# A change to a kernel

A Trainium2 kernel in raw Bass. Each change is traced through the code before it is run; then its result is given, and at the end why.

## The inputs

From the reference program:

~~~python
kernel_name = 'mk_perceiver_d4_seqx_r4_7c42d2'
~~~

The reference program's inputs, by name, type and shape:

~~~text
x: float32 [16, 64, 256]
ctx_512: float32 [16, 1601, 128]
L0_xattn_ln1_g: float32 [256]
L0_xattn_ln1_b: float32 [256]
L0_xattn_ln2_g: float32 [256]
L0_xattn_ln2_b: float32 [256]
L0_xattn_a1_wq: float32 [16, 256, 32]
L0_xattn_a1_wk: float32 [16, 256, 32]
L0_xattn_a1_wv: float32 [16, 256, 32]
L0_xattn_a1_li1_w: float32 [512, 256]
L0_xattn_a1_li1_b: float32 [256]
L0_xattn_a1_lnx_g: float32 [256]
L0_xattn_a1_lnx_b: float32 [256]
L0_xattn_a1_lny_g: float32 [256]
L0_xattn_a1_lny_b: float32 [256]
L0_xattn_a1_ln3_g: float32 [256]
L0_xattn_a1_ln3_b: float32 [256]
L0_xattn_a1_li2_w: float32 [256, 1024]
L0_xattn_a1_li2_b: float32 [1024]
L0_xattn_a1_li3_w: float32 [1024, 256]
L0_xattn_a1_li3_b: float32 [256]
L0_xattn_a2_wq: float32 [16, 256, 32]
L0_xattn_a2_wk: float32 [16, 128, 32]
L0_xattn_a2_wv: float32 [16, 128, 32]
L0_xattn_a2_li1_w: float32 [512, 256]
L0_xattn_a2_li1_b: float32 [256]
L0_xattn_a2_lnx_g: float32 [256]
L0_xattn_a2_lnx_b: float32 [256]
L0_xattn_a2_lny_g: float32 [128]
L0_xattn_a2_lny_b: float32 [128]
L0_xattn_a2_ln3_g: float32 [256]
L0_xattn_a2_ln3_b: float32 [256]
L0_xattn_a2_li2_w: float32 [256, 1024]
L0_xattn_a2_li2_b: float32 [1024]
L0_xattn_a2_li3_w: float32 [1024, 256]
L0_xattn_a2_li3_b: float32 [256]
L0_attn_Wq: float32 [256, 256]
L0_attn_Wk: float32 [256, 256]
L0_attn_Wv: float32 [256, 256]
L0_attn_Wo: float32 [256, 256]
L0_attn_lq1: float32 [16]
L0_attn_lk1: float32 [16]
L0_attn_lq2: float32 [16]
L0_attn_lk2: float32 [16]
L0_attn_ln_g: float32 [32]
L0_attn_ln_b: float32 [32]
L0_ffn_router_W: float32 [256, 8]
L0_ffn_router_b: float32 [8]
L0_ffn_ln_g: float32 [8, 256]
L0_ffn_ln_b: float32 [8, 256]
L0_ffn_W1: float32 [8, 256, 1024]
L0_ffn_b1: float32 [8, 1024]
L0_ffn_W2: float32 [8, 1024, 256]
L0_ffn_b2: float32 [8, 256]
L1_xattn_Wq: float32 [256, 256]
L1_xattn_bq: float32 [256]
L1_xattn_Wk: float32 [128, 256]
L1_xattn_bk: float32 [256]
L1_xattn_Wv: float32 [128, 256]
L1_xattn_bv: float32 [256]
L1_xattn_Wo: float32 [256, 256]
L1_xattn_bo: float32 [256]
L1_attn_norm_w: float32 [256]
L1_attn_norm_b: float32 [256]
L1_attn_W_in: float32 [256, 512]
L1_attn_W_gate: float32 [256, 512]
L1_attn_W_dt: float32 [512, 512]
L1_attn_b_dt: float32 [512]
L1_attn_W_B: float32 [512, 16]
L1_attn_W_C: float32 [512, 16]
L1_attn_A_log: float32 [512, 16]
L1_attn_W_out: float32 [512, 256]
L1_ffn_router_w: float32 [8, 256]
L1_ffn_w1_w: float32 [8, 1024, 256]
L1_ffn_w1_b: float32 [8, 1024]
L1_ffn_w2_w: float32 [8, 256, 1024]
L1_ffn_w2_b: float32 [8, 256]
L1_ffn_wg_w: float32 [8, 1024, 256]
L1_ffn_wg_b: float32 [8, 1024]
L2_xattn_Wq: float32 [256, 256]
L2_xattn_bq: float32 [256]
L2_xattn_Wk: float32 [128, 256]
L2_xattn_bk: float32 [256]
L2_xattn_Wv: float32 [128, 256]
L2_xattn_bv: float32 [256]
L2_attn_key_w: float32 [256, 256]
L2_attn_key_b: float32 [256]
L2_attn_vq_w: float32 [512, 256]
L2_attn_out_w: float32 [256, 256]
L2_attn_out_b: float32 [256]
L2_ffn_W_gate: float32 [256, 8]
L2_ffn_W1: float32 [8, 256, 1024]
L2_ffn_b1: float32 [8, 1024]
L2_ffn_W2: float32 [8, 1024, 256]
L2_ffn_b2: float32 [8, 256]
L3_xattn_Wq: float32 [256, 256]
L3_xattn_Wkv: float32 [512, 128]
L3_xattn_Wo: float32 [256, 256]
L3_attn_ln_gamma: float32 [256]
L3_attn_ln_beta: float32 [256]
L3_attn_w_qkv: float32 [256, 3072]
L3_attn_w_out: float32 [1024, 256]
L3_attn_b_out: float32 [256]
L3_ffn_router_prob: float32 [4, 512, 4]
L3_ffn_norm_w: float32 [256]
L3_ffn_norm_b: float32 [256]
L3_ffn_q_w: float32 [256, 256]
L3_ffn_q_b: float32 [256]
L3_ffn_k_w: float32 [256, 256]
L3_ffn_k_b: float32 [256]
L3_ffn_v_w: float32 [256, 256]
L3_ffn_v_b: float32 [256]
L3_ffn_o_w: float32 [256, 256]
L3_ffn_o_b: float32 [256]
~~~

## The kernel

This version passes the check below. Parts that the changes do not touch are left out, as marked.

~~~python
from contextlib import ExitStack
import concourse.bass as bass
from concourse import mybir
LAYERS = (0, 1, 2, 3, 4, 5, 6, 7, 8, 9, 10, 11)
F32 = mybir.dt.float32
F32R = mybir.dt.float32r
U32 = mybir.dt.uint32
ALU = mybir.AluOpType
ACT = mybir.ActivationFunctionType
AX_X = mybir.AxisListType.X
P = 128
BATCH, SEQ, DIM = 16, 64, 256
TOKENS = BATCH * SEQ
TILES = TOKENS // P
HALVES = TOKENS // 512
DC = DIM // P
KEYS, CDIM = 1601, 128
KT = -(-KEYS // P)
# ... lines 19 to 21 left out
BANKS = 8
# ... lines 23 to 25 left out
        self.sem = sem
        self.past = 0
    def at(self, n):
        return n + self.past
    def passed(self, n):
        self.past += n
class Core:
# ... lines 33 to 36 left out
        self.PS = hold.enter_context(nc.psum_tensor("PS", [P, BANKS, 512], F32))
        self.X = self.sb(hold, "residual", [P, TILES, DIM])
        self.ident = self.sb(hold, "ident", [P, P])
        self.ones_row = self.sb(hold, "ones_row", [1, P])
    def sb(self, own, name, shape, dtype=F32):
        self.serial += 1
        return own.enter_context(self.nc.sbuf_tensor(f"{name}_{self.serial}", shape, dtype))
    def semaphores(self, name, n):
        return [self.semaphore(f"{name}_{u}") for u in range(n)]
    def semaphore(self, name):
        if name not in self.known:
            self.known[name] = Count(self.hold.enter_context(self.nc.semaphore(name)))
        return self.known[name]
class Weights(dict):
    loads = ()
def weights(core, own, pre="", **shapes):
# ... lines 53 to 55 left out
    for name, shape in shapes.items():
# ... lines 57 to 68 left out
        def _(sp):
            for dst, src, landed in loads:
                sp.dma_start(dst, src).then_inc(landed.sem, 16)
# ... lines 72 to 74 left out
def normalize(core, src, dst, gain=None, shift=None, loads=(), clear=None, turned=None):
    nc, PS = core.nc, core.PS
    step, var_ready, dev_ready = core.semaphore("norm_step"), core.semaphore("variance_ready"), core.semaphore("deviation_ready")
    cleared, stats_done, inverted = core.semaphore("zero_ready"), core.semaphore("norm_stats"), core.semaphore("deviation_inverted")
    tile_halves = [range(h * TILES // HALVES, (h + 1) * TILES // HALVES) for h in range(HALVES)]
    ready, by_act, by_dve = core.semaphore("fill_ready"), core.semaphore("fill_taken_act"), core.semaphore("fill_taken_dve")
    fills = 0
    if turned is not None:
        to, to_gain, to_shift = turned
# ... lines 84 to 90 left out
    with ExitStack() as own:
# ... lines 92 to 95 left out
        with nc.Block() as block:
# ... lines 97 to 99 left out
                def _(pool):
                    nc.gpsimd.memset(clear[:], 0.0).then_inc(cleared.sem, 1)
                    pool.wait_ge(cleared.sem, cleared.at(1))
            @block.vector
            def _(dve):
# ... lines 105 to 115 left out
                for h, tiles in enumerate(tile_halves):
                    at = slice(tiles[0], tiles[-1] + 1)
                    dve.wait_ge(dev_ready.sem, dev_ready.at(h + 1))
                    nc.vector.reciprocal(rstd[:, at], rstd[:, at]).then_inc(inverted.sem, 1)
                    dve.wait_ge(inverted.sem, inverted.at(h + 1))
                    for t in tiles:
                        if gain is None:
                            nc.vector.tensor_scalar(dst[:, t, :], src[:, t, :], moments[:, t, 0:1], rstd[:, t:t + 1],
                                                    ALU.subtract, ALU.mult).then_inc(step.sem, 1)
                        else:
                            nc.vector.scalar_tensor_tensor(dst[:, t, :], src[:, t, :], moments[:, t, 0:1], gain[:],
                                                           ALU.subtract, ALU.mult).then_inc(step.sem, 1)
# ... lines 128 to 154 left out
            def _(act):
# ... lines 156 to 162 left out
                for f in act_fills:
                    c, out, bank = place(f)
                    act.wait_ge(ready.sem, ready.at(f + 1))
                    nc.scalar.activation(out, bank, ACT.Identity,
                                         bias=0.0 if to_gain is None else to_shift[:, c:c + 1],
                                         scale=1.0 if to_gain is None else to_gain[:, c:c + 1]).then_inc(by_act.sem, 1)
# ... lines 169 to 179 left out
    def _(act):
        wait_weights(core, act)
        for f in range(0, fills, 2):
            act.wait_ge(ready.sem, ready.at(f + 1))
            act_op(f).then_inc(by_act.sem, 1)
    @block.vector
    def _(dve):
        wait_weights(core, dve)
        for f in range(1, fills, 2):
            dve.wait_ge(ready.sem, ready.at(f + 1))
            dve_op(f).then_inc(by_dve.sem, 1)
# ... lines 191 to 194 left out
def turn(core, src, chunks, dst, gain=None, shift=None):
    nc, PS = core.nc, core.PS
    ready, by_act, by_dve = core.semaphore("fill_ready"), core.semaphore("fill_taken_act"), core.semaphore("fill_taken_dve")
# ... lines 198 to 201 left out
    def act_op(f):
        c, out, bank = place(f)
        return nc.scalar.activation(out, bank, ACT.Identity,
                                    bias=0.0 if shift is None else shift[:, c:c + 1],
                                    scale=1.0 if gain is None else gain[:, c:c + 1])
    def dve_op(f):
        c, out, bank = place(f)
# ... lines 209 to 212 left out
    with nc.Block() as block:
        @block.tensor
        def _(pe):
            for f in range(fills):
                c, half = f // HALVES, f % HALVES
                wait_bank(pe, f, by_act, by_dve)
                for j in range(4):
                    last = nc.tensor.transpose(PS[:, f % BANKS, j * P:(j + 1) * P],
                                               src[:, half * 4 + j, c * P:(c + 1) * P], core.ident[:])
                last.then_inc(ready.sem, 1)
# ... lines 223 to 226 left out
def linear_turned(core, src, w, dst, bias=None, func=ACT.Identity, rows=P, stores=()):
    nc, PS = core.nc, core.PS
    ready, by_act, by_dve = core.semaphore("fill_ready"), core.semaphore("fill_taken_act"), core.semaphore("fill_taken_dve")
    kc = src.shape[1]
    fills = dst.shape[1] * HALVES
# ... lines 232 to 236 left out
        m, out, bank = place(f)
        return nc.scalar.activation(out, bank, func, bias=0.0 if bias is None else bias[:, m:m + 1])
    def dve_op(f):
        m, out, bank = place(f)
# ... lines 241 to 263 left out
            def _(act):
                wait_weights(core, act)
                for f in range(fills):
                    act.wait_ge(ready.sem, ready.at(f + 1))
                    act_op(f).then_inc(by_act.sem, 1)
# ... lines 269 to 274 left out
def linear_rows(core, src, w, dst, bias=None, base=None):
    nc, PS = core.nc, core.PS
    ready, taken = core.semaphore("rows_ready"), core.semaphore("rows_taken")
    kc, n_all = src.shape[1], dst.shape[2]
    cuts = [(n, min(512, n_all - n)) for n in range(0, n_all, 512)]
    fills = [(t, n, k) for t in range(TILES) for n, k in cuts]
    with nc.Block() as block:
# ... lines 282 to 291 left out
                    last = nc.tensor.matmul(out, src[:, c, t * P:(t + 1) * P], w[:, c, n:n + k],
                                            start=(c == 0 and bias is None), stop=(c == kc - 1))
                last.then_inc(ready.sem, 1)
        @block.vector
        def _(dve):
            for f, (t, n, k) in enumerate(fills):
                dve.wait_ge(ready.sem, ready.at(f + 1))
                if base is None:
                    ins = nc.vector.tensor_copy(dst[:, t, n:n + k], PS[:, f % BANKS, 0:k])
                else:
                    ins = nc.vector.tensor_tensor(dst[:, t, n:n + k], PS[:, f % BANKS, 0:k], base[:, t, n:n + k],
                                                  ALU.add)
                ins.then_inc(taken.sem, 1)
    ready.passed(len(fills))
    taken.passed(len(fills))
def vector_steps(core, steps):
    nc, step = core.nc, core.semaphore("vector_step")
    with nc.Block() as block:
        @block.vector
        def _(dve):
            wait_weights(core, dve)
            for n, run in enumerate(steps):
                if n:
                    dve.wait_ge(step.sem, step.at(n))
                run().then_inc(step.sem, 1)
    step.passed(len(steps))
def add(core, dst, a, b):
# ... lines 319 to 485 stand in the diff
    stored.passed(16 * len(pairs))
    if pairs:
        @block.sync
        def _(sp):
            for dst, src in pairs:
                sp.dma_start(dst, src).then_inc(stored.sem, 16)
            sp.wait_ge(stored.sem, whole)
def store(core, pairs):
    with core.nc.Block() as block:
        start_stores(core, block, pairs)
PRODUCTS = ((0, 0), (0, 1), (1, 0))
class ContextRoom:
    def __init__(self, core, own, y_bufs, chunks, blocks, spare=()):
        self.y = [core.sb(own, "context_rows", [P, KT, CDIM]) for _ in range(y_bufs - len(spare))] + list(spare)
        self.landed = core.semaphores("context_landed", y_bufs)
        self.blocks = blocks
        self.q_tile = core.sb(own, "q_tile", [P, 2, chunks, blocks * SEQ])
        self.loads = [load for slot in range(y_bufs) for load in self.rows(core, slot, slot)]
    def rows(self, core, b, slot):
        context, t = core.dram["ctx_512"], self.y[slot]
        return [(t[:, 0:KT - 1, :], context[bass.ds(b, 1), 0:(KT - 1) * P, :].rearrange("a (k p) c -> p (a k) c", p=P),
                 self.landed[slot]),
                (t[0:KLAST, KT - 1, :], context[bass.ds(b, 1), (KT - 1) * P:KEYS, :].rearrange("a p c -> p (a c)"),
                 self.landed[slot])]
def context_attention(core, room, qT, queries, q_fills, q_cols, norm, gain, wv_of, sums, pairs, heads_in, per_group, unroll,
                      scale, d_out):
    nc, PS = core.nc, core.PS
    y, y_bufs, y_landed, q_tile, blocks = room.y, len(room.y), room.landed, room.q_tile, room.blocks
# ... lines 514 to 517 left out
    q_staged = core.semaphores("tile_staged", 2)
    s_ready, m_ready, e_done = core.semaphore("scores_ready"), core.semaphore("max_ready"), core.semaphore("exps_ready")
    turned, t_act, t_dve = core.semaphore("squares_turned"), core.semaphore("lead_taken"), core.semaphore("rest_taken")
    y_lead, y_split, y_begun = core.semaphore("context_lead"), core.semaphore("context_split"), core.semaphore("split_begun")
    o_ready, o_taken = core.semaphore("weighted_ready"), core.semaphore("weighted_taken")
    f_ready, f_taken, step = core.semaphore("out_ready"), core.semaphore("out_taken"), core.semaphore("softmax_step")
    sum_done, inv_done = core.semaphore("row_sum_ready"), core.semaphore("row_scale_ready")
    turns = BATCH // unroll
    steps_all = BATCH * pairs
    per_turn = unroll * pairs
    groups_all = steps_all // per_group
    groups_batch = pairs // per_group
    groups = unroll * groups_batch
    wide = per_group * P
    even = KEYS + KEYS % 2
    halves = (slice(0, 1024), slice(1024, KEYS))
    ahead = q_fills + 4
    per_step = ahead // pairs
    ring = 2 if per_step == 1 else 3
    kept = 2 if per_step == 1 else 4
    parts = [list(range(KT))[KT * n // per_group:KT * (n + 1) // per_group] for n in range(per_group)]
    S = PS[:, 0:4, :].rearrange("p b n -> p (b n)")
    O_ps = PS[:, 7, 0:wide]
# ... lines 541 to 544 left out
    with ExitStack() as own:
        yp = [core.sb(own, "context_part", [P, kept, KT, CDIM], F32R) for _ in range(2)]
        yT = [core.sb(own, "context_turned", [P, 2, even], F32R) for _ in range(2)]
        qs = [core.sb(own, "queries", [P, 2, pairs * P], F32R) for _ in range(2)]
        probs = core.sb(own, "probs", [P, 2, KEYS])
        probsT = [core.sb(own, "probs_turned", [P, 2, KT, wide], F32R) for _ in range(2)]
        OT = core.sb(own, "weighted", [P, 2, wide])
# ... lines 552 to 556 left out
        top = core.sb(own, "row_max", [P, 2, 2])
        bias = core.sb(own, "minus_max", [P, 2])
        total = core.sb(own, "row_sum", [P, per_turn, 2])
        warm = core.sb(own, "warm", [1, 1])
        inverse = core.sb(own, "row_scale", [P, 4, per_group])
        def brings(it, local):
            return not (isinstance(it, int) and it == turns - 1 and local >= per_turn - pairs)
        def fill_number(it, local, at):
            n = it * per_turn + local
            if isinstance(n, int) and n == 0:
                return ahead + at - 2
            missing = max(0, local - (per_turn - pairs)) if isinstance(it, int) and it == turns - 1 else 0
# ... lines 569 to 573 left out
        def place(it, local, at):
            return fill_number(it if isinstance(it, int) else 2, local, at) % ring
# ... lines 576 to 617 left out
        def act_bring(act, e, b, number, bank):
            (lead, _), fill, factor = brought(e, b, bank)
            act.wait_ge(turned.sem, turned.at(number + 1))
            if factor is None:
                nc.scalar.copy(lead, fill).then_inc(t_act.sem, 1)
            else:
                nc.scalar.activation(lead, fill, ACT.Identity, scale=factor[:, 0:1]).then_inc(t_act.sem, 1)
        def dve_bring(dve, e, b, number, bank):
            (lead, rest), fill, factor = brought(e, b, bank)
            dve.wait_ge(t_act.sem, t_act.at(number + 1))
            if factor is None:
                nc.vector.tensor_tensor(rest, fill, lead, ALU.subtract).then_inc(t_dve.sem, 1)
            else:
                nc.vector.scalar_tensor_tensor(rest, fill, factor[:, 0:1], lead, ALU.mult,
                                               ALU.subtract).then_inc(t_dve.sem, 1)
# ... lines 633 to 642 left out
        def pe_scores(pe, it, local, first):
# ... lines 644 to 647 left out
            for half in range(2):
# ... lines 649 to 657 left out
                last.then_inc(s_ready.sem, 1)
# ... lines 659 to 667 left out
        def pe_weighted(pe, it, local, blocks):
# ... lines 669 to 672 left out
            if blocks[0] == 0:
                pe.wait_ge(t_dve.sem, t_dve.at(turn_number(it, local - 1, 3) + 3))
                pe.wait_ge(y_split.sem, y_split.at(it * unroll + back // pairs + 1))
                pe.wait_ge(o_taken.sem, o_taken.at(it * groups + back // per_group + 1))
# ... lines 677 to 681 left out
            if blocks[-1] == KT - 1:
                last.then_inc(o_ready.sem, 1)
        def pe_out(pe, it, local):
# ... lines 685 to 687 left out
            pe.wait_ge(o_taken.sem, o_taken.at(g + 2))
# ... lines 689 to 699 left out
        def act_turn(act, it, local, half):
            for j in (2 * half, 2 * half + 1):
                out, bank = turned_part(0, it, local, j)
                act.wait_ge(turned.sem, turned.at(turn_number(it, local, j) + 1))
                nc.scalar.copy(out, bank).then_inc(t_act.sem, 1)
        def act_exp(act, it, local, half):
# ... lines 706 to 708 left out
            nc.scalar.activation(probs[:, local % 2, cols], S[:, cols], ACT.Exp, bias=bias[:, local % 2:local % 2 + 1],
                                 scale=scale, accum_out=total[:, local, half:half + 1]).then_inc(e_done.sem, 1)
# ... lines 711 to 717 left out
        def dve_stats(dve, b, part):
            slot, n = landed_slot(b), b[0] * unroll + b[1]
            ks = stats_parts[part]
# ... lines 721 to 843 left out
        def split_rows(pool, it, u):
            b, slot, v = (it, u), landed_slot((it, u)), u % kept
            cuts = ((slice(0, P), slice(0, KT - 1)), (slice(0, KLAST), slice(KT - 1, KT)))
            if norm:
# ... lines 848 to 851 left out
                wide = [(y[slot][r, k, :], moments[r, k, 0:1], rstd[r, k].unsqueeze(2), [r.stop, k.stop - k.start, CDIM])
# ... lines 853 to 867 left out
            for n, (r, k) in enumerate(cuts):
                ins = nc.gpsimd.tensor_tensor(yp[1][r, v, k, :], y[slot][r, k, :], yp[0][r, v, k, :], ALU.subtract)
# ... lines 870 to 883 left out
            def _(pool):
                for u in range(unroll):
                    split_rows(pool, 0, u)
                with pool.Fori(1, turns) as it:
                    for u in range(unroll):
                        split_rows(pool, it, u)
            @block.tensor
            def _(pe):
                wait_weights(core, pe)
                run(pe, pe_step, pe_bring)
            @block.scalar
            def _(act):
                wait_weights(core, act)
                nc.scalar.activation(warm[:], core.ident[0:1, 0:1], ACT.Exp)
                run(act, act_step, act_bring)
# ... lines 899 to 944 left out
def turn_sums(core, sums, pairs, d, dst, shift, loads=()):
    nc, PS = core.nc, core.PS
    ready, by_act, by_dve = core.semaphore("fill_ready"), core.semaphore("fill_taken_act"), core.semaphore("fill_taken_dve")
    chunks = pairs * d // P
    flat = sums[:].rearrange("p b h d -> p b (h d)")
# ... lines 950 to 954 left out
        bank = PS[:, f % BANKS, :].rearrange("p (b a s) -> p b a s", b=4, a=2)[:, :, half, :]
# ... lines 956 to 970 left out
        def _(act):
            wait_weights(core, act)
            for f in range(0, fills, 2):
                act.wait_ge(ready.sem, ready.at(f + 1))
                for half in range(2):
                    out, bank, bias = place(f, half)
                    nc.scalar.activation(out, bank, ACT.Identity, bias=bias).then_inc(by_act.sem, 1)
        @block.vector
        def _(dve):
            wait_weights(core, dve)
            for f in range(1, fills, 2):
                dve.wait_ge(ready.sem, ready.at(f + 1))
                for half in range(2):
                    out, bank, bias = place(f, half)
                    nc.vector.tensor_scalar(out, bank, bias, None, ALU.add).then_inc(by_dve.sem, 1)
    for s in (ready, by_act, by_dve):
        s.passed(fills)
def mlp(core, pre, rows, extra=[]):
# ... lines 989 to 995 left out
        normalize(core, rows, hat, loads=w.loads + extra, turned=(hatT, w["ln3_g"], w["ln3_b"]))
        linear_turned(core, hatT, w["li2_w"], inner, w["li2_b"], ACT.Gelu)
        linear_rows(core, inner, w["li3_w"], rows, w["li3_b"], rows)
def l0_xattn(core):
    X, nc = core.X, core.nc
    with ExitStack() as layer:
# ... lines 1002 to 1006 left out
        for a, heads, d in (("a1", 16, 32), ("a2", 16, 32)):
            inner = heads * d
            pre = f"L0_xattn_{a}_"
            with ExitStack() as own:
# ... lines 1011 to 1019 left out
                if a == "a1":
                    R = core.sb(own, "r", [P, TILES, DIM])
                    with ExitStack() as work:
                        hat = core.sb(work, "hat", [P, TILES, DIM])
                        normT = core.sb(work, "norm_turned", [P, DC, TOKENS])
                        qT = core.sb(work, "qT", [P, inner // P, TOKENS])
                        kT = core.sb(work, "kT", [P, inner // P, TOKENS])
# ... lines 1027 to 1041 left out
                        sums = core.sb(work, "sums", [P, BATCH, heads // 2, d])
                        vb = core.sb(work, "v_bias", [P, inner // P])
                        wv = core.sb(work, "wv_scaled", [P, inner])
                        qT = core.sb(work, "qT", [P, inner // P, TOKENS])
# ... lines 1046 to 1070 left out
    nc, PS = core.nc, core.PS
    ready, step = core.semaphore("rows_ready"), core.semaphore("vector_step")
# ... lines 1073 to 1075 left out
        def _(pe):
            wait_weights(core, pe)
            for k in range(chunks):
                last = nc.tensor.matmul(PS[:, k, 0:1], wv[:, 0, k * P:(k + 1) * P], shift[:, 0:1], start=True, stop=True)
            last.then_inc(ready.sem, 1)
        @block.vector
        def _(dve):
            wait_weights(core, dve)
            nc.vector.tensor_scalar(scaled[:], wv[:, 0, :], gain[:, 0:1], None, ALU.mult).then_inc(step.sem, 1)
            dve.wait_ge(ready.sem, ready.at(1))
            nc.vector.tensor_copy(bias[:], PS[:, 0:chunks, 0]).then_inc(step.sem, 1)
# ... lines 1087 to 1090 left out
    heads, d, dv, pad = 8, 16, 32, 32
# ... lines 1092 to 1097 left out
        qT = core.sb(own, "qT", [P, 4, TOKENS])
        kT = core.sb(own, "kT", [P, 4, TOKENS])
        V = core.sb(own, "v", [P, TILES, DIM])
        O = core.sb(own, "o", [P, TILES, DIM])
        lam = core.sb(own, "lam", [P, 4])
        normalize(core, X, U, loads=w.loads, turned=(uT, None, None))
# ... lines 1104 to 1117 left out
        rows = TILES * heads
# ... lines 1119 to 1140 left out
    nc, step = core.nc, core.semaphore("scalar_step")
    with nc.Block() as block:
        @block.scalar
        def _(act):
            wait_weights(core, act)
            run().then_inc(step.sem, 1)
    step.passed(1)
def top_two(core, own, scores, iota):
    nc, step = core.nc, core.semaphore("vector_step")
# ... lines 1150 to 1174 left out
def gate_bias(core, gates, b2, acc, bank, xT=None):
    nc, PS = core.nc, core.PS
    ready, taken, rows_ready, rows_taken = (core.semaphore("fill_ready"), core.semaphore("fill_taken_act"),
                                            core.semaphore("rows_ready"), core.semaphore("rows_taken"))
    up_lead, w_lead = core.semaphore("up_weight_lead"), core.semaphore("weight_lead")
# ... lines 1180 to 1194 left out
            def _(pool):
                for n, k in enumerate(bank.up_names):
                    pool.wait_ge(up_lead.sem, up_lead.at(n + 1))
                    bank.rest(nc.gpsimd, k)
# ... lines 1199 to 1228 left out
    def __init__(self, core, own, w1, w2, b1, wm=None, bm=None, gain=None, shift=None):
        self.core, self.source = core, {"up": w1, "down": w2}
# ... lines 1231 to 1234 left out
        self.parts = {k: [core.sb(own, "part_" + k, sizes[k], F32R) for _ in range(2)] for k in self.source}
# ... lines 1236 to 1256 left out
def experts(core, bank, xT, gates, acc, func):
    nc, PS = core.nc, core.PS
    FC = 4 * DC
    mult, affine = bank.bm is not None, bank.gain is not None
    b1s, bms, gs, ss = bank.b1, bank.bm, bank.gain, bank.shift
    up_names, h, split = bank.up_names, bank.h, bank.split
    begun, act_begun, w_lead = core.semaphore("split_begun"), core.semaphore("hidden_begun"), core.semaphore("weight_lead")
# ... lines 1264 to 1282 left out
            def _(sp):
                with sp.Fori(1, EXPERTS) as e:
                    for k in bank.source:
                        sp.wait_ge(split[k].sem, split[k].at(e))
                        bank.load(sp, k, e)
# ... lines 1288 to 1433 left out
    def __init__(self, core, own, pre, up, down, b1, second=None, b_second=None, gain=None, shift=None):
# ... lines 1435 to 1450 left out
def routed_experts(core, bank, rows, first, second, share, b2, iota, func, skip=None):
    nc, PS, X = core.nc, core.PS, core.X
# ... lines 1453 to 1455 left out
    mult, affine = "second" in bank.w, "gain" in bank.col
    up_names = ("up", "second") if mult else ("up",)
    x_bank, y_bank, small_bank = 4, 5, 7
    step, ones_made, counted, prefix = (core.semaphore("vector_step"), core.semaphore("ones_made"), core.semaphore("counted"),
                                        core.semaphore("prefix_ready"))
# ... lines 1461 to 1470 left out
    y_ready, y_moved, summed = core.semaphore("down_ready"), core.semaphore("down_taken"), core.semaphore("gathered_added")
# ... lines 1472 to 1475 left out
        both = core.sb(own, "both", [P, TILES, EXPERTS])
# ... lines 1477 to 1483 left out
        pos = core.sb(own, "positions", [P, TILES, EXPERTS])
# ... lines 1485 to 1500 left out
        flat = lambda t: t[:].rearrange("p a b -> p (a b)")
# ... lines 1502 to 1543 left out
                def then(ins):
                    done[0] += 1
                    ins.then_inc(step.sem, 1)
                    dve.wait_ge(step.sem, step.at(done[0]))
# ... lines 1548 to 1740 left out
        bank = RoutedExperts(core, own, "L0_ffn_", "W1", "W2", "b1", gain="ln_g", shift="ln_b")
# ... lines 1742 to 1764 left out
        bank = RoutedExperts(core, own, "L1_ffn_", "wg_w", "w2_w", "wg_b", "w1_w", "w1_b")
        bank.filled.passed(bank.fills)
        U = core.sb(own, "u", [P, TILES, DIM])
        probs = core.sb(own, "probs", [P, TILES, EXPERTS])
        top = core.sb(own, "top", [P, TILES])
# ... lines 1770 to 1779 left out
    wide = lambda a: a[:].unsqueeze(2).broadcast_to([P, TILES, EXPERTS])
# ... lines 1781 to 1794 left out
        bank = Experts(core, own, d["L2_ffn_W1"], d["L2_ffn_W2"], d["L2_ffn_b1"])
# ... lines 1796 to 1801 left out
        top = core.sb(own, "top", [P, TILES])
        normalize(core, X, U, loads=w.loads + bank.loads, turned=(uT, None, None))
# ... lines 1804 to 1859 left out
    nc, PS = core.nc, core.PS
# ... lines 1861 to 1863 left out
    ident, mask = core.ident, made.head_mask
# ... lines 1865 to 1887 left out
        def _(act):
            act.wait_ge(constants_made.sem, constants_made.at(2 * DC + 2 if biased else 1))
            for f in range(fills):
                c, out, bank = place(f, 0)
                act.wait_ge(ready.sem, ready.at(f + 1))
                nc.scalar.activation(out, bank, ACT.Identity, bias=made.bq[:, c, 0:1] if biased else 0.0,
                                     scale=mask[:, 0:1]).then_inc(by_act.sem, 1)
# ... lines 1895 to 1948 left out
    nc, PS = core.nc, core.PS
    heads, d, groups = 16, 16, 4
    wide = d + 1
    keys_of = [min(P, KEYS - k * P) for k in range(KT)]
    turns = (KT + 1) // 2
    total = BATCH * turns
# ... lines 1955 to 1959 left out
    s_ready, max_done = core.semaphore("scores_ready"), core.semaphore("block_max_ready")
    top_ready, m_ready = core.semaphore("max_ready"), core.semaphore("shift_ready")
    side_ready, side_act, side_dve = core.semaphore("side_ready"), core.semaphore("side_taken_act"), core.semaphore("side_taken_dve")
    av_done, o_taken = core.semaphore("weighted_ready"), core.semaphore("weighted_taken")
    norm_done = core.semaphore("out_taken")
    filled, cleared, inverted = core.semaphore("constants_ready"), core.semaphore("wo_cleared"), core.semaphore("row_scale_ready")
# ... lines 1966 to 2016 left out
        kT = core.sb(own, "keys_turned", [P, 2, DC, KEYS])
        V = core.sb(own, "values", [P, 2, KT, heads, wide])
        probs = core.sb(own, "probs_turned", [P, ring, groups, 2, DC, P])
        part = core.sb(own, "block_max", [P, 2, DC, groups, 4])
        M = core.sb(own, "row_max", [P, groups, 32])
        shift = core.sb(own, "minus_max", [P, 2, DC, P], F32R)
        ones = core.sb(own, "ones_wide", [P, P], F32R)
        O = core.sb(own, "weighted", [P, 2, 4 * SEQ])
        inverse = core.sb(own, "row_scale", [P, 2, 4 * SEQ])
# ... lines 2026 to 2048 left out
            def _(pool):
                nc.gpsimd.memset(wo[:], 0.0).then_inc(cleared.sem, 1)
                nc.gpsimd.memset(M[:], 0.0).then_inc(filled.sem, 1)
                nc.gpsimd.memset(ones[:].bitcast(F32), 1.0).then_inc(filled.sem, 1)
                nc.gpsimd.memset(V[:, :, :, :, d:wide], 1.0).then_inc(filled.sem, 1)
# ... lines 2054 to 2097 left out
                            last = nc.tensor.matmul(PS[:, bank_of("scores", t + s_lead, i), n * cols:(n + 1) * cols], Q[rows, c, b, :],
                                                    kT[rows, b % 2, c, lo:lo + cols], start=True, stop=True)
# ... lines 2100 to 2108 left out
                        nc.tensor.matmul(PS[:, bank_of("turned", t, i), 0:many * 2 * P].rearrange("p (k s) -> p k s", k=many), ones[rows, :],
                                         shift[rows, b % 2].rearrange("p c s -> p (c s)").unsqueeze(1).broadcast_to([32, many, 2 * P]),
                                         start=True, stop=False, skip_group_check=True)
# ... lines 2112 to 2117 left out
                                last = nc.tensor.matmul(PS[0:kk, bank_of("turned", t, i), at:at + P],
                                                        kT[rows, b % 2, c, kt * P:kt * P + kk], Q[rows, c, b, :],
                                                        start=False, stop=True, skip_group_check=True)
# ... lines 2121 to 2330 left out
            def _(sp):
                for i in range(slots, TILES):
                    sp.wait_ge(o_ready.sem, o_ready.at(i - slots + 1))
                    for dst, src, there in room.loads_of(core, i):
                        sp.dma_start(dst, src).then_inc(there.sem, 16)
            @block.gpsimd
            def _(pool):
                wait_weights(core, pool)
                nc.gpsimd.tensor_tensor(X[:], X[:], bv[:].unsqueeze(1).broadcast_to([P, TILES, DIM]), ALU.add).then_inc(biased.sem, 1)
# ... lines 2340 to 2535 left out
        def _(sp):
            sp.wait_ge(bc_taken.sem, bc_taken.at(bc_fills))
            sp.dma_start(core.dram["bc_turned"], bcT[:, 0, :]).then_inc(bc_stored.sem, 16)
            sp.wait_ge(bc_stored.sem, bc_stored.at(16))
# ... lines 2540 to 2565 left out
        def _(dve):
            for f in range(bc_fills):
                dve.wait_ge(ready.sem, ready.at(f + 1))
                nc.vector.tensor_copy(bcT[:, 0, cols(f)], PS[0:n_bc, f, :]).then_inc(bc_taken.sem, 1)
            dve.wait_ge(soft.sem, soft.at(4))
            for n, run in enumerate(steps):
                if n:
                    dve.wait_ge(step.sem, step.at(n))
                run().then_inc(step.sem, 1)
# ... lines 2575 to 2619 left out
            def _(act):
                nc.scalar.activation(warm[:], core.ident[0:1, 0:1], ACT.Exp)
                for n, (h, s, c) in enumerate(items):
                    if n >= 2:
                        act.wait_ge(h_ready.sem, h_ready.at(n - 1))
                    nc.scalar.activation(decay_bank(n), dt[:, c, cols(h)], ACT.Exp,
                                         scale=A[:, c, s:s + 1]).then_inc(decay_ready.sem, 1)
# ... lines 2627 to 2682 left out
            def _(pe):
                for n, (h, s, c) in enumerate(items):
                    pe.wait_ge(*taken(n))
                    if h and s == 0 and c == 0:
                        pe.wait_ge(y_taken.sem, y_taken.at(h))
                    nc.tensor.matmul(PS[:, c, :], core.ident[:], prod[:, n % prod_ring, :], start=(s == 0),
                                     stop=(s == states - 1)).then_inc(summed.sem, 1)
# ... lines 2690 to 2753 left out
            def _(sp):
                for e in range(d):
                    u = e % rows_ring
                    if e >= rows_ring:
                        sp.wait_ge(h_ready.sem, h_ready.at((e - rows_ring + 1) * DC))
                    for h in range(per):
                        sp.dma_start(Vb[h * d:(h + 1) * d, :, u, :],
                                     vrows[h, e:e + 1].broadcast_to([d, DC, TOKENS])).then_inc(landed[u].sem, 16)
            @block.scalar
            def _(act):
                for c in range(DC):
                    nc.scalar.copy(keep(c), kT[:, c, :]).then_inc(k_moved.sem, 1)
                for n, to in enumerate((q_sum, cum_sum)):
                    for f in range(fills):
                        act.wait_ge(sums_ready.sem, sums_ready.at(n * fills + f + 1))
                        nc.scalar.copy(to[:, f // HALVES, f % HALVES * 512:(f % HALVES + 1) * 512],
                                       PS[:, f, :]).then_inc(sums_taken.sem, 1)
# ... lines 2771 to 2881 left out
            def _(act):
                for f in range(fills):
                    act.wait_ge(ready.sem, ready.at(f + 1))
                    nc.scalar.copy(x_of(f), PS[:, f % ring, :]).then_inc(copied.sem, 1)
            @block.gpsimd
            def _(pool):
                wait_weights(core, pool)
                for f in range(fills):
                    pool.wait_ge(swapped.sem, swapped.at(f + 1))
                    x = by_batch(x_of(f))
                    nc.gpsimd.tensor_tensor(x, x, wide(cos), ALU.mult).then_inc(cos_done.sem, 1)
# ... lines 2893 to 2974 left out
            def _(dve):
                nc.vector.memset(core.ones_row[:], 1.0).then_inc(first.sem, 1)
                wait_weights(core, dve)
            @block.tensor
            def _(pe):
                wait_weights(core, pe)
            @block.scalar
            def _(act):
                wait_weights(core, act)
# ... lines 2984 to 3128 left out
~~~

## The check

Each version is built for the chip and then run in the instruction-level simulator with its race detector on. The run must end, and the outputs must be finite and agree with the reference within bounds. A version can fail by a data race, a semaphore race, a deadlock, NaN or inf, wrong values, a read of memory that it has not written, or a refusal by the build. The simulator fills memory that was never written with NaN and refuses most reads of bytes that still belong to an earlier tile.

## Change 1, to the kernel above

~~~diff
--- before.py
+++ after.py
@@ -319,167 +319,175 @@
     vector_steps(core, [lambda: core.nc.vector.tensor_tensor(dst[:], a[:], b[:], ALU.add)])
 def self_attention(core, qT, kT, V, O, heads, d, dv, scale, mask=None, minus_lam=None):
     nc, PS = core.nc, core.PS
-    qc = qT.shape[1]
     groups = P // d
-    per = heads // groups
+    pairs = heads // 2
+    deep = pairs // groups
+    per_fill = 4
+    tfills = pairs // per_fill
     diff = minus_lam is not None
-    og = groups // 2 if diff else groups
-    squares = og * per
-    tfills = squares // 4
-    qk_staged, v_staged = core.semaphores("qk_staged", 2), core.semaphores("v_staged", 2)
+    t_bank, o_bank = 4, 6
+    sum_bank, sum_col = (2, 0) if d == 64 else (o_bank, 448)
     s_ready, shifted = core.semaphore("scores_ready"), core.semaphore("scores_shifted")
-    exps, probs = core.semaphore("exps_ready"), core.semaphore("squares_ready")
+    exps, summed, masked = core.semaphore("exps_ready"), core.semaphore("row_sums_ready"), core.semaphore("exps_masked")
+    moved, inverted = core.semaphore("row_sums_moved"), core.semaphore("row_scale_ready")
     turned, t_act = core.semaphore("squares_turned"), core.semaphore("squares_taken_act")
-    o_ready, o_taken, step = core.semaphore("out_ready"), core.semaphore("out_taken"), core.semaphore("softmax_step")
-    begun = core.semaphore("scores_begun")
-    steps = 4 + (1 if diff else 0) + (1 if mask is not None else 0)
-    def head_of(pos):
-        g, k = pos // per, pos % per
-        return k * og + g
+    o_ready, o_taken = core.semaphore("out_ready"), core.semaphore("out_taken")
+    topped, signed, scaled = core.semaphore("row_max_ready"), core.semaphore("row_scale_signed"), core.semaphore("out_scaled")
+    tokens = lambda i, y: slice(i * P + y * SEQ, i * P + (y + 1) * SEQ)
     with ExitStack() as own:
-        qs = core.sb(own, "q_tile", [P, 2, qc, P])
-        ks = core.sb(own, "k_tile", [P, 2, qc, P])
-        vs = core.sb(own, "v_tile", [P, 2, V.shape[2]])
-        E = core.sb(own, "exps", [P, groups, per, SEQ])
-        squares_sb = core.sb(own, "squares", [P, og, per, P])
-        turned_sb = core.sb(own, "squares_turned", [P, squares, P])
-        top = core.sb(own, "row_max", [P, groups, per])
-        total = core.sb(own, "row_sum", [P, groups, per])
+        E = core.sb(own, "exps", [P, 2, groups, deep, 2, SEQ])
+        kept = core.sb(own, "exps_masked", [P, 2, groups, deep, 2, SEQ]) if mask is not None else E
+        ET = core.sb(own, "exps_turned", [P, 2, pairs, P])
+        top = core.sb(own, "row_max", [P, groups, deep, 2])
+        total = core.sb(own, "row_sum", [P, 2, groups, deep, 2])
+        inverse = core.sb(own, "row_scale", [P, 2, heads])
+        parts = core.sb(own, "out_parts", [P, heads, dv]) if diff else None
         warm = core.sb(own, "warm", [1, 1])
-        S = PS[:, 0:groups, 0:per * SEQ].rearrange("p g (k t) -> p g k t", t=SEQ)
-        flat = squares_sb[:].rearrange("p g k s -> p (g k) s")
-        O_ps = PS[:, 6:8, :].rearrange("p b n -> p (b n)")
-        wide = squares * dv
+        S = PS[:, 0:groups, 0:deep * P].rearrange("p g (k y t) -> p g k y t", y=2, t=SEQ)
+        def over_keys(x):
+            return x.unsqueeze(4).broadcast_to([P, groups, deep, 2, SEQ])
         with nc.Block() as block:
-            @block.sync
-            def _(sp):
-                def load_qk(i, u):
-                    sp.dma_start(qs[:, u], qT[:, :, bass.ds(i * P, P)]).then_inc(qk_staged[u].sem, 16)
-                    sp.dma_start(ks[:, u], kT[:, :, bass.ds(i * P, P)]).then_inc(qk_staged[u].sem, 16)
-                def load_v(i, u):
-                    sp.dma_start(vs[:, u], V[:, bass.ds(i, 1), :].rearrange("p a n -> p (a n)")).then_inc(v_staged[u].sem, 16)
-                for u in range(2):
-                    load_qk(u, u)
-                    load_v(u, u)
-                with sp.Fori(1, TILES // 2) as it:
-                    for u in range(2):
-                        i = it * 2 + u
-                        sp.wait_ge(s_ready.sem, s_ready.at(i - 1))
-                        load_qk(i, u)
-                        sp.wait_ge(o_ready.sem, o_ready.at(i - 1))
-                        load_v(i, u)
             @block.tensor
             def _(pe):
-                def scores(i, pair, u):
-                    pe.wait_ge(qk_staged[u].sem, qk_staged[u].at(pair * 32 + 32))
-                    if not (isinstance(i, int) and i == 0):
+                def scores(i):
+                    if i:
                         pe.wait_ge(shifted.sem, shifted.at(i))
-                    if d == 64:
-                        pe.sem_inc(begun.sem, 1)
-                    for h in range(heads):
-                        g, k = h % groups, h // groups
-                        for b in range(2):
-                            last = nc.tensor.matmul(PS[b * SEQ:(b + 1) * SEQ, g, k * SEQ:(k + 1) * SEQ],
-                                                    qs[g * d:(g + 1) * d, u, k, b * SEQ:(b + 1) * SEQ],
-                                                    ks[g * d:(g + 1) * d, u, k, b * SEQ:(b + 1) * SEQ],
-                                                    start=True, stop=True)
+                    for j0 in range(0, pairs, groups):
+                        for turn in range(2):
+                            for y in range(2):
+                                for g in range(groups):
+                                    x = g % 2
+                                    j = j0 + (g // 2 + (groups // 2) * ((x + turn) % 2) if groups == 4 else (x + turn) % 2)
+                                    k = (2 * j + x) // groups
+                                    rows = slice(g * d, (g + 1) * d)
+                                    at = (j // groups) * P + y * SEQ
+                                    last = nc.tensor.matmul(PS[x * SEQ:(x + 1) * SEQ, j % groups, at:at + SEQ],
+                                                            qT[rows, k, tokens(i, y)], kT[rows, k, tokens(i, y)],
+                                                            start=True, stop=True)
                     last.then_inc(s_ready.sem, 1)
-                def output(i, pair, u):
-                    pe.wait_ge(probs.sem, probs.at(i * 2 + 2))
-                    for j in range(tfills):
-                        pe.wait_ge(t_act.sem, t_act.at(i * tfills + j + 1))
-                        for m in range(4):
-                            last = nc.tensor.transpose(PS[:, 4 + j % 2, m * P:(m + 1) * P], flat[:, 4 * j + m, :],
-                                                       core.ident[:])
-                        last.then_inc(turned.sem, 1)
-                    pe.wait_ge(v_staged[u].sem, v_staged[u].at(pair * 16 + 16))
-                    pe.wait_ge(t_act.sem, t_act.at(i * tfills + tfills + 2))
-                    pe.wait_ge(o_taken.sem, o_taken.at(i + 1))
-                    for pos in range(squares):
-                        h = head_of(pos)
-                        last = nc.tensor.matmul(O_ps[:, h * dv:(h + 1) * dv], turned_sb[:, pos, :],
-                                                vs[:, u, h * dv:(h + 1) * dv], start=True, stop=True)
-                    last.then_inc(o_ready.sem, 1)
-                scores(0, 0, 0)
-                with pe.Fori(0, TILES // 2 - 1) as it:
-                    scores(it * 2 + 1, it, 1)
-                    output(it * 2, it, 0)
-                    scores(it * 2 + 2, it + 1, 0)
-                    output(it * 2 + 1, it, 1)
-                scores(TILES - 1, TILES // 2 - 1, 1)
-                output(TILES - 2, TILES // 2 - 1, 0)
-                output(TILES - 1, TILES // 2 - 1, 1)
+                def sums(i):
+                    pe.wait_ge(summed.sem, summed.at(i + 1))
+                    if i:
+                        pe.wait_ge(inverted.sem, inverted.at(i))
+                    for x, y in ((0, 0), (0, 1), (1, 0), (1, 1)):
+                        out = PS[y * SEQ:(y + 1) * SEQ, sum_bank + x, sum_col:sum_col + pairs].rearrange("p (g k) -> p g k", k=deep)
+                        last = nc.tensor.matmul(out, core.ident[:, x * SEQ:(x + 1) * SEQ], total[:, i % 2, :, :, y], start=True, stop=True)
+                    last.then_inc(moved.sem, 1)
+                def turn_exps(i, f):
+                    n = i * tfills + f
+                    if mask is None:
+                        pe.wait_ge(exps.sem, exps.at(i + 1))
+                    else:
+                        pe.wait_ge(masked.sem, masked.at(i * deep + (f + 1) * deep // tfills))
+                    if n >= 2:
+                        pe.wait_ge(t_act.sem, t_act.at(n - 1))
+                    for m in range(per_fill):
+                        j = f * per_fill + m
+                        last = nc.tensor.transpose(PS[:, t_bank + n % 2, m * P:(m + 1) * P],
+                                                   kept[:, i % 2, j % groups, j // groups].rearrange("p y t -> p (y t)"), core.ident[:])
+                    last.then_inc(turned.sem, 1)
+                def output(i, f):
+                    pe.wait_ge(t_act.sem, t_act.at(i * tfills + f + 1))
+                    if i and f == 0:
+                        pe.wait_ge(o_taken.sem, o_taken.at(2 * i))
+                    for j0 in range(f * per_fill, (f + 1) * per_fill, 2):
+                        for turn in range(2):
+                            for x in range(2):
+                                for y in range(2):
+                                    j = j0 + (y + turn) % 2
+                                    rows = slice(y * SEQ, (y + 1) * SEQ)
+                                    at = (j // 2 * 2 + x) * dv
+                                    h = j if diff else 2 * j + x
+                                    last = nc.tensor.matmul(PS[rows, o_bank + j % 2, at:at + dv], ET[rows, i % 2, j, x * SEQ:(x + 1) * SEQ],
+                                                            V[rows, i, h * dv:(h + 1) * dv], start=True, stop=True)
+                    if f == tfills - 1:
+                        last.then_inc(o_ready.sem, 1)
+                scores(0)
+                for i in range(TILES):
+                    if i + 1 < TILES:
+                        scores(i + 1)
+                    for f in range(tfills):
+                        turn_exps(i, f)
+                    sums(i)
+                    for f in range(tfills):
+                        output(i, f)
             @block.vector
             def _(dve):
                 def softmax(i):
-                    later = not (isinstance(i, int) and i == 0)
-                    done = [0]
-                    def then(ins):
-                        done[0] += 1
-                        ins.then_inc(step.sem, 1)
-                        dve.wait_ge(step.sem, step.at(i * steps + 1 + done[0]))
                     dve.wait_ge(s_ready.sem, s_ready.at(i + 1))
-                    then(nc.vector.tensor_reduce(top[:], S, AX_X, ALU.max))
-                    if later:
-                        dve.wait_ge(probs.sem, probs.at(i * 2))
-                    nc.vector.tensor_tensor(E[:], S, top[:].unsqueeze(3).broadcast_to([P, groups, per, SEQ]),
-                                            ALU.subtract).then_inc(shifted.sem, 1)
+                    nc.vector.tensor_reduce(top[:], S, AX_X, ALU.max).then_inc(topped.sem, 1)
+                    dve.wait_ge(topped.sem, topped.at(i + 1))
+                    if i >= 2:
+                        dve.wait_ge(turned.sem, turned.at((i - 1) * tfills))
+                    nc.vector.tensor_tensor(E[:, i % 2], S, over_keys(top[:]), ALU.subtract).then_inc(shifted.sem, 1)
                     dve.wait_ge(exps.sem, exps.at(i + 1))
-                    then(nc.vector.tensor_reduce(total[:], E[:], AX_X, ALU.add))
-                    then(nc.vector.reciprocal(total[:], total[:]))
+                    if i >= 2:
+                        dve.wait_ge(moved.sem, moved.at(i - 1))
+                    nc.vector.tensor_reduce(total[:, i % 2], E[:, i % 2], AX_X, ALU.add).then_inc(summed.sem, 1)
+                def take(i):
+                    u = i % 2
+                    dve.wait_ge(moved.sem, moved.at(i + 1))
+                    nc.vector.reciprocal(inverse[:, u].rearrange("p (k g x) -> p x g k", g=groups, x=2),
+                                         PS[:, sum_bank:sum_bank + 2, sum_col:sum_col + pairs].rearrange("p x (g k) -> p x g k", k=deep)
+                                         ).then_inc(inverted.sem, 1)
+                    dve.wait_ge(inverted.sem, inverted.at(i + 1))
                     if diff:
-                        odd = total[:, 1::2, :]
-                        then(nc.vector.tensor_scalar(odd, odd, minus_lam, None, ALU.mult))
-                    then(nc.vector.tensor_tensor(E[:], E[:], total[:].unsqueeze(3).broadcast_to([P, groups, per, SEQ]),
-                                                 ALU.mult))
-                    if mask is not None:
-                        Ef = E[:].rearrange("p g k t -> p (g k) t")
-                        then(nc.vector.tensor_tensor(Ef, Ef, mask[:].unsqueeze(1).broadcast_to([P, heads, SEQ]), ALU.mult))
-                    if later:
-                        dve.wait_ge(turned.sem, turned.at(i * tfills))
+                        odd = inverse[:, u, 1::2]
+                        nc.vector.tensor_scalar(odd, odd, minus_lam, None, ALU.mult).then_inc(signed.sem, 1)
+                        dve.wait_ge(signed.sem, signed.at(i + 1))
+                    dve.wait_ge(o_ready.sem, o_ready.at(i + 1))
+                    to = parts[:] if diff else O[:, i, :].rearrange("p (h n) -> p h n", n=dv)
                     for b in range(2):
-                        rows = slice(b * SEQ, (b + 1) * SEQ)
-                        out = squares_sb[rows, :, :, b * SEQ:(b + 1) * SEQ]
-                        if diff:
-                            ins = nc.vector.tensor_tensor(out, E[rows, 0::2], E[rows, 1::2], ALU.add)
-                        else:
-                            ins = nc.vector.tensor_copy(out, E[rows])
-                        ins.then_inc(probs.sem, 1)
-                def take(i):
-                    dve.wait_ge(o_ready.sem, o_ready.at(i + 1))
-                    nc.vector.tensor_copy(O[:, bass.ds(i, 1), :].rearrange("p a n -> p (a n)"),
-                                          O_ps[:, 0:wide]).then_inc(o_taken.sem, 1)
-                nc.vector.memset(squares_sb[:], 0.0).then_inc(step.sem, 1)
-                dve.wait_ge(step.sem, step.at(1))
-                dve.sem_inc(o_taken.sem, 1)
-                softmax(0)
-                with dve.Fori(1, TILES) as i:
+                        by_bank = lambda a: a.rearrange("p (q b x) n -> p b q x n", b=2, x=2)[:, b]
+                        scale_of = inverse[:, u].rearrange("p (q b x) -> p b q x", b=2, x=2)[:, b]
+                        nc.vector.tensor_tensor(by_bank(to), PS[:, o_bank + b, 0:pairs * dv].rearrange("p (q x n) -> p q x n", x=2, n=dv),
+                                                scale_of.unsqueeze(3).broadcast_to([P, pairs // 2, 2, dv]), ALU.mult).then_inc(o_taken.sem, 1)
+                    if diff:
+                        dve.wait_ge(o_taken.sem, o_taken.at(2 * i + 2))
+                        nc.vector.tensor_tensor(O[:, i, :].rearrange("p (j n) -> p j n", n=dv), parts[:, 0::2], parts[:, 1::2],
+                                                ALU.add).then_inc(scaled.sem, 1)
+                        dve.wait_ge(scaled.sem, scaled.at(i + 1))
+                for i in range(TILES):
                     softmax(i)
-                    take(i - 1)
+                    if i:
+                        take(i - 1)
                 take(TILES - 1)
+            if mask is not None:
+                @block.gpsimd
+                def _(pool):
+                    for i in range(TILES):
+                        pool.wait_ge(exps.sem, exps.at(i + 1))
+                        if i >= 2:
+                            pool.wait_ge(turned.sem, turned.at((i - 1) * tfills))
+                        for k in range(deep):
+                            nc.gpsimd.tensor_tensor(kept[:, i % 2, :, k], E[:, i % 2, :, k],
+                                                    mask[:].unsqueeze(1).unsqueeze(1).broadcast_to([P, groups, 2, SEQ]),
+                                                    ALU.mult).then_inc(masked.sem, 1)
             @block.scalar
             def _(act):
+                def take_turned(i, f):
+                    n = i * tfills + f
+                    act.wait_ge(turned.sem, turned.at(n + 1))
+                    if i >= 2 and f == 0:
+                        act.wait_ge(o_ready.sem, o_ready.at(i - 1))
+                    nc.scalar.copy(ET[:, i % 2, f * per_fill:(f + 1) * per_fill, :].rearrange("p m s -> p (m s)"),
+                                   PS[:, t_bank + n % 2, :]).then_inc(t_act.sem, 1)
                 nc.scalar.activation(warm[:], core.ident[0:1, 0:1], ACT.Exp)
-                act.sem_inc(t_act.sem, 2)
-                with act.Fori(0, TILES) as i:
+                for i in range(TILES):
                     act.wait_ge(shifted.sem, shifted.at(i + 1))
-                    nc.scalar.activation(E[:], E[:], ACT.Exp, scale=scale).then_inc(exps.sem, 1)
-                    for j in range(tfills):
-                        act.wait_ge(turned.sem, turned.at(i * tfills + j + 1))
-                        nc.scalar.copy(turned_sb[:, 4 * j:4 * j + 4, :].rearrange("p m s -> p (m s)"),
-                                       PS[:, 4 + j % 2, :]).then_inc(t_act.sem, 1)
-    for u in range(2):
-        qk_staged[u].passed(32 * TILES // 2)
-        v_staged[u].passed(16 * TILES // 2)
-    for s in (s_ready, shifted, exps, o_ready):
+                    nc.scalar.activation(E[:, i % 2], E[:, i % 2], ACT.Exp, scale=scale).then_inc(exps.sem, 1)
+                    for f in range(tfills):
+                        take_turned(i, f)
+    for s in (s_ready, shifted, exps, summed, moved, inverted, o_ready, topped):
         s.passed(TILES)
-    o_taken.passed(TILES + 1)
-    probs.passed(2 * TILES)
-    if d == 64:
-        begun.passed(TILES)
+    o_taken.passed(2 * TILES)
     turned.passed(tfills * TILES)
-    t_act.passed(tfills * TILES + 2)
-    step.passed(steps * TILES + 1)
+    t_act.passed(tfills * TILES)
+    if diff:
+        signed.passed(TILES)
+        scaled.passed(TILES)
+    if mask is not None:
+        masked.passed(deep * TILES)
 def start_stores(core, block, pairs):
     stored = core.semaphore("stored")
     whole = stored.at(16 * len(pairs))
~~~

### Trace

1. Hunks in order.
   - Header: `pairs`, `deep`, `per_fill`, `tfills`; `t_bank, o_bank = 4, 6`; `sum_bank, sum_col`; new semaphores.
   - Buffers: `E` doubled, `kept`, `ET`, `top`, `total`, `inverse`, `parts`. The staged q/k/v tiles, the sync block and `squares_sb` go.
   - PE: `scores`, `sums`, `turn_exps`, `output`, unrolled over 8 tiles.
   - DVE: `softmax`, `take`.
   - Pool: a masking block writing `kept`.
   - ACT: exps, `take_turned`.
   - End: the `passed` counts.

2. Shapes. For d = 32 and heads = 16: `groups` 4, `pairs` 8, `deep` 2, `tfills` 2. S takes banks 0 to 3, columns 0 to 255, turned squares take banks 4 and 5, and outputs take 6 and 7. `sum_bank, sum_col` is (6, 448), so the sums lie in columns 448 to 455 of banks 6 and 7. Outputs reach `pairs * dv` = 256 at dv = 32, so the columns are disjoint. For d = 64 the sums use banks 2 and 3, which S leaves free. The call lines are left out, but `l0_xattn` builds `qT` and `kT` for heads 16, d 32, and another layer has `pad = 32` with four 128-row chunks.

3. Do the scores put the right head in the right place? With groups 4, turn 0, j0 = 0: g = 0 gives j 0, x 0, k 0; g = 1 gives j 2, x 1, head 5, k 1; g = 2 gives j 1, x 0, head 2, k 0; g = 3 gives j 3, x 1, head 7, k 1. Each head satisfies h % 4 = g. A given bank and partition half has j % 4 and x fixed, hence one row group, so no two row tiles write one bank × quadrant. The groups = 2 form works alike.

4. Staging removal. The loads of `qs`, `ks` and `vs` go along with their waits; the matmuls now read `qT`, `kT` and `V` directly, written by earlier blocks. The unroll makes `tokens(i, y)` static. Old wait pairs on `qk_staged` and `v_staged` have no reader left.

5. E reuse. Softmax(2) writes `E[:, 0]` after `turned.at(tfills)`, which means both fills of tile 0 have been transposed. With a mask, that transpose had waited on `masked`, so Pool's reads are over too; ACT's exps of tile 0 preceded the transpose. `kept` has the same wait in Pool. `masked.at(i * deep + (f + 1) * deep // tfills)` gives 1 and 2 for tile 0, and fill f covers k = f. Correct.

6. ET reuse. `take_turned(2, 0)` waits `o_ready.at(1)`, meaning output(0) is complete. `output(i, f)` waits `t_act.at(i * tfills + f + 1)`. Banks 4 and 5: fill n = 2 waits `t_act.at(1)`, so the copy of fill 0 is done. These hold.

7. Index check of the result. A transposed square has partitions (y t) and columns (x s). `ET[rows, i % 2, j, x * SEQ:...]` against `V[rows, ...]` lands at partitions y, bank 6 + j % 2, column block j // 2 * 2 + x. `by_bank` reads head q * 4 + b * 2 + x = 2j + x, which agrees, as does `inverse` through "(k g x)". The sums matmul selects rows x * 64 of `total` with `ident` and puts them on partition half y, bank x, which matches too. `parts[:, 0::2]` plus `parts[:, 1::2]` forms the pair difference, with `odd` signed.

8. Operand rank: `tensor_tensor(E[:, i % 2], S, over_keys(top[:]))` has free dims g, k, y, t. The Trainium skill describes one tensor_tensor layout with three 3-D patterns. Would four dims be refused? In S, k and y merge (128 = 2 * 64); in `top`, g, k and y are contiguous; E is contiguous. All three therefore reduce to g, (k y), t. Whether the builder merges them is not printed, so this remains a small risk.

9. Deadlock? PE goes scores(0), scores(1) after `shifted` 1, turn(0), sums(0) after `summed` 1, output(0), scores(2) after `shifted` 2, turn(1), sums(1) after `summed` 2 and `inverted` 1. DVE goes softmax(0), softmax(1), take(0). Softmax(1) needs only `s_ready` 2 and `exps` 2. Take(0) needs `moved` 1 and `o_ready` 1, both already behind PE. At the end, sums(7) waits `inverted` 7 from take(6)'s reciprocal, which needs `moved` 7 from sums(6). No cycle.

10. Is PE kept off banks 6 and 7 while DVE reads them, in the d = 32 form? First pair: sums(0) increments `moved`, and PE goes straight on to output(0). Its waits are `t_act` 1 and 2, and nothing from DVE, since `if i and f == 0` skips tile 0. These matmuls write banks 6 and 7, all four quadrants. DVE, after softmax(1), meets `moved.at(1)` and runs `nc.vector.reciprocal(...)` reading `PS[:, 6:8, 448:456]`. Its next wait, `o_ready`, comes only after the reciprocal. Nothing orders output(0) against this read, in either direction.

11. Second pair, a middle trip: sums(1) waits `summed.at(2)`, raised by softmax(1) before take(0), and `inverted.at(1)`, raised by take(0)'s reciprocal. Take(0) then reads `PS[:, o_bank + b, 0:256]` through its two multiplies, raising `o_taken` to 2. The wait `o_taken.at(2 * i)` stands in `output(1, 0)`, issued after sums(1). So sums(1) may write columns 448 to 455 of banks 6 and 7 during DVE's reads of those banks. Turn(1) and scores(2) ahead of it wait only on `exps` or `masked`, `t_act` and `shifted`.

12. Do disjoint columns excuse this? The Trainium skill's PSUM page says a TensorE write and a VectorE read in one bank × quadrant at once collide even at disjoint columns, returning wrong data, and asks for semaphores by bank and quadrant. Both accesses span all 128 partitions, so no quadrant separates them. Row-by-row overlap is not needed.

13. Can the d = 64 form escape? There the sums sit in banks 2 and 3, written only by sums(i), which waits `inverted.at(i)`; output banks are guarded by `o_taken.at(2 * i)` and `o_ready`. It is clean, but the d = 32 calls are not.

14. Counts: `o_taken` gains two per tile and passes 2 * TILES; `turned` and `t_act` pass 16; `masked` passes deep * 8; `signed` and `scaled` pass 8 under `diff`. All agree with the increments.

15. Weighing: indexing, buffer reuse and counts close. The unordered sharing of banks 6 and 7 between `sums`/`output` on PE and `take` on DVE is met from the first tile of a d = 32 call, and no line closes it. Residual doubt is whether the detector works by bank or by bytes; operand rank is a lesser one. The forecast is a PSUM bank conflict.

Verdict before the run: it fails with a data race (chance of passing: 33 in 100).

### Result

The version failed with a data race.

~~~text
PsumBankConflict: PSUM bank conflict (core 0): DVE READ(PS) and the earlier PE WRITE(PS) both use PSUM bank 6, partitions 0-31, and nothing orders them: the earlier instruction is PE instruction #175 and engine DVE is only synchronized with PE instructions through #156.
Prior Instruction I-630 :  PE Matmult out=[dt.float32@PS_set+3232:[[4096, 64], [1, 32]]] in=[dt.float32@v_32_set+288:[[4096, 64], [1, 32]], dt.float32@exps_turned_40_set+576:[[2048, 64], [1, 64]]] start_tensor_calc=True stop_tensor_calc=True tile_size=(64, 64) tile_position=(0, 0) 
Current Instruction I-1228 : DVE Reciprocal wait:S[row_sums_moved]>=1 out=[dt.float32@row_scale_43_set:[[32, 128], [1, 2], [2, 4], [8, 2]]] in=[dt.float32@PS_set+3520:[[4096, 128], [512, 2], [1, 8]]]  update:S[row_scale_ready]++1
~~~

## Trying a fix

Step 10 found it: I-1228 is `take(0)`'s reciprocal (`row_sums_moved` >= 1) reading columns 448 to 455 of bank 6; I-630, PE #175, is an `output(0)` matmul writing columns 296 to 327. Step 11's slip, `sums` during the multiplies of `take`, is mended too.

~~~diff
--- before.py
+++ after.py
@@ -370,4 +370,5 @@
                     if i:
                         pe.wait_ge(inverted.sem, inverted.at(i))
+                        pe.wait_ge(o_taken.sem, o_taken.at(2 * i))
                     for x, y in ((0, 0), (0, 1), (1, 0), (1, 1)):
                         out = PS[y * SEQ:(y + 1) * SEQ, sum_bank + x, sum_col:sum_col + pairs].rearrange("p (g k) -> p g k", k=deep)
@@ -389,6 +390,6 @@
                 def output(i, f):
                     pe.wait_ge(t_act.sem, t_act.at(i * tfills + f + 1))
-                    if i and f == 0:
-                        pe.wait_ge(o_taken.sem, o_taken.at(2 * i))
+                    if f == 0:
+                        pe.wait_ge(inverted.sem, inverted.at(i + 1))
                     for j0 in range(f * per_fill, (f + 1) * per_fill, 2):
                         for turn in range(2):
~~~

`output(i, 0)` now follows the reciprocal of `take(i)`, and `sums(i)` follows both multiplies of `take(i - 1)`. No cycle arises: `scores(i + 1)` and the turns stand before `sums(i)`, so `softmax(i + 1)` can finish and reach `take(i)`. The moved `o_taken` wait still guards `output`, because `sums(i)` precedes it. No count or buffer changes. The remaining risk is a later fault that this early stop hid, in the masked or `diff` form. Chance of passing: 84 in 100.

The patched version passed the check.

The run confirms that the build and the check accept the patched waits; on a chip it was not run. The cause's "columns 296 to 327" is false: 3232 less 3072 gives columns 160 to 191. The patch cures both orderings and gives up `output(i, 0)` overlapping the reciprocal. In the d = 64 form, with sums in banks 2 and 3, the new `inverted` wait is unneeded, and the `o_taken` wait need only stand before `output`, as it did. No run tested the `sums` hunk alone, so its need rests on the code read in step 11.

## Why change 1 failed

What decides is that a TensorE write and a VectorE read of one bank × quadrant must be ordered whatever the columns, as the message and the Trainium skill's PSUM page have it. Before the change the row sums stayed in SBUF, and `o_taken` guarded the one read of banks 6 and 7. On a chip overlapping accesses raise `PSUM_COLLISION` and corrupt reads, so harm is real if they coincide (not run).

The trace in hindsight. The forecast was right. Step 10 decided it and names the reported pair.

Step 10 is false in "Its next wait, `o_ready`": the next wait is `inverted.at(i + 1)`, with `o_ready` after it. Step 9 is false in "Softmax(1) needs only `s_ready` 2 and `exps` 2": it also waits `topped.at(2)`, raised by DVE itself. No deadlock follows, also with the patch's waits.

Step 4's "written by earlier blocks" and step 2's call shapes rest partly on left-out lines. The message settles step 15's doubt: for this PE write and DVE read of PSUM the detector works by bank and quadrant, not by bytes. Reaching simulation settles step 8's rank doubt for this call. Step 11's pair holds in the code, though no run reported it; the patched version orders it.

To carry over. When a change places a small result in spare columns of PSUM banks that another stage writes, check that any two accesses by different engines (TensorE, VectorE, ScalarE) to one bank × quadrant are ordered, whichever comes first, the first loop trip included.
